# Cross-attention block followed by shared and top-two routed expert layers

A Trainium2 kernel in raw Bass, and a series of changes to it. Each change is traced through the code, then its result is given.

The kernel walks eight pairs of sequences through four units each: the tensor engine issues masked scores, probability transposes and value matmuls, while the steps listed in `PLAN` prepare the projections of the next pair and the router logits of the previous one. Those steps alternate between the two PSUM banks of `step_bank`; the tensor engine raises `xb_ready`, the scalar engine makes the high part and raises `xb_hi`, and the vector engine, or the scalar engine for v and r, raises `xb_free` when the bank has been read. The vector engine also runs the softmax shift, normalisation, residual and layer-norm statistics, and GPSIMD computes the reciprocal standard deviations. Afterwards the tokens are ranked by expert and scattered to DRAM, and shared and routed tiles run through a feed-forward pipeline whose weights sit in a ring of three places. All ordering between engines comes from explicit semaphore counts.

## The inputs

The reference program's inputs, by name, type and shape:

~~~text
x: float32 [16, 128, 256]
ctx_1024: float32 [16, 128, 256]
mask_Bx1x1xS2_ik0: int32 [16, 1, 1, 128]
mask_1x1xSxS2_ik0: int32 [1, 1, 128, 128]
L0_xattn_Wq: float32 [256, 256]
L0_xattn_bq: float32 [256]
L0_xattn_Wk: float32 [256, 256]
L0_xattn_bk: float32 [256]
L0_xattn_Wv: float32 [256, 256]
L0_xattn_bv: float32 [256]
L0_ffn_Ws1: float32 [256, 1024]
L0_ffn_bs1: float32 [1024]
L0_ffn_Ws2: float32 [512, 256]
L0_ffn_bs2: float32 [256]
L0_ffn_We1: float32 [12, 256, 1536]
L0_ffn_be1: float32 [12, 1536]
L0_ffn_We2: float32 [12, 768, 256]
L0_ffn_be2: float32 [12, 256]
L0_ffn_Wr: float32 [256, 12]
L0_ffn_br: float32 [12]
~~~

## The kernel

This version passes the check below. Parts that the changes do not touch are left out, as marked.

~~~python
import concourse.bass as bass
from concourse import mybir
P = 128
B, S, D = 16, 128, 256
H, HD = 16, 16
N = B * S
PAIRS = B // 2
E = 12
HR, HS = 3 * D, 2 * D
KC = D // P
TAU = 1.5
EPS = 1e-5
FILL = -1e30
TILES = N // P
SLOTS = (2 * N + (P - 1) * E + (E - 2)) // P
RING = 3
W1R, W2R = KC * 2 * HR, (HR // P) * D
W1S, W2S = KC * 2 * HS, (HS // P) * D
SLOT_W = 2 * (W1R + W2R)
VW = 2 * HD
ROWS = E + 2
BW = 2 * HR + D
SHARED_ROW, V_ROW = E, E + 1
C_ID, C_UP = 0, P
C_LOQ = 2 * P
C_LOB = C_LOQ + 1
C_ROW = C_LOB + 1
C_RANK = C_ROW + 1
C_SLOT = C_RANK + E
C_STEP = C_SLOT + SLOTS
C_ALL = C_STEP + E - 1
def build(nc, x_d, ctx_d, pad_d, sub_d, wq_d, wk_d, wv_d, bq_d, bk_d, bias_d, ws1_d, ws2_d, w1_d,
# ... lines 33 to 35 left out
    ALU, ACT, AX = mybir.AluOpType, mybir.ActivationFunctionType, mybir.AxisListType
    vec, act, pool, pe_ = nc.vector, nc.scalar, nc.gpsimd, nc.tensor
    xn2_dram = nc.dram_tensor("xn2_dram", (N, D), f32, kind="Internal").ap()
    rows_in = nc.dram_tensor("rows_in", (SLOTS * P, D), f32, kind="Internal").ap()
    rows_out = nc.dram_tensor("rows_out", (SLOTS * P, D), f32, kind="Internal").ap()
    at = [((nc.sbuf_base + 63) // 64) * 64]
    def size(shape, dt):
        n = 1
        for k in shape[1:]:
            n *= k
        return n * (2 if dt == bf16 else 4)
    offset_of = {}
    def put(name, shape, dt, where=at):
        t = nc.alloc_sbuf_tensor_at(name, shape, dt, offset=where[0])
        offset_of[name] = where[0]
        where[0] += (size(shape, dt) + 31) // 32 * 32
        return t
# ... lines 53 to 161 left out
    slot_r = put("slot_r", [P, SLOTS], f32, rt)
    assert rt[0] <= nc.sbuf_top
    ga = [ring_at]
    gath = put("gath", [P, TILES, 2, D], f32, ga)
    ident = const[:, C_ID:C_ID + P]
    ps_s = nc.alloc_psum_tensor("ps_s", [P, 4, 512], f32)
    ps_t = nc.alloc_psum_tensor("ps_t", [P, 2, 512], f32)
    ps_o = nc.alloc_psum_tensor("ps_o", [P, 512], f32)
    ps_x = nc.alloc_psum_tensor("ps_x", [P, 512], f32)
    step_bank = [ps_x[:, :], ps_t[:, 1, :]]
    assert len(step_bank) == 2
    def sem(name):
        return nc.alloc_semaphore(name)
    const_in, x_in, x_rest_in, ctx_in, wq_in, wk_in, wv_in = map(sem, (
        "const_in", "x_in", "x_rest_in", "ctx_in", "wq_in", "wk_in", "wv_in"))
    bias_in, mask_in, misc_in, zero_out, shared_in = map(sem, (
        "bias_in", "mask_in", "misc_in", "zero_out", "shared_in"))
    consts_ready, masks_ready, w_hi, w_ready, bias_cut_done, bias_ready = map(sem, (
        "consts_ready", "masks_ready", "w_hi", "w_ready", "bias_cut_done", "bias_ready"))
    scores_ready, shifted, maxed, exp_done, pt_ready, pt_copied, pv_done, normed = map(sem, (
        "scores_ready", "shifted", "maxed", "exp_done", "pt_ready", "pt_copied", "pv_done", "normed"))
    ot_copied, ot_ready = sem("ot_copied"), sem("ot_ready")
    xb_ready, xb_hi, xb_free, ln1_var, ln1_rs, ln2_var, ln2_rs, xn1_ready, xn2_ready, xn2_saved = map(sem, (
        "xb_ready", "xb_hi", "xb_free", "ln1_var", "ln1_rs", "ln2_var", "ln2_rs", "xn1_ready",
        "xn2_ready", "xn2_saved"))
    vstep, mstep, nstep, ln1_bn, pstep, pstep2, pconv = map(sem, (
        "vstep", "mstep", "nstep", "ln1_bn", "pstep", "pstep2", "pconv"))
    zero_ready = sem("zero_ready")
    chosen_ready, ranks_ready, tables_ready, rows_ready, scattered, ex_ready, gap_ready = map(sem, (
        "chosen_ready", "ranks_ready", "tables_ready", "rows_ready", "scattered", "ex_ready", "gap_ready"))
    xrow_in, xt_ready, xt_hi, xt_lo = map(sem, ("xrow_in", "xt_ready", "xt_hi", "xt_lo"))
    up_ready = [sem("up_ready0"), sem("up_ready1")]
    gelu_done = [sem("gelu_done0"), sem("gelu_done1")]
    hid_done = [sem("hid_done0"), sem("hid_done1")]
    ht_ready = [sem("ht_ready0"), sem("ht_ready1")]
    ht_hi = [sem("ht_hi0"), sem("ht_hi1")]
    ht_lo = [sem("ht_lo0"), sem("ht_lo1")]
    y_ready, y_done, y_out, sel_up_ready, sel_down_ready = map(sem, (
        "y_ready", "y_done", "y_out", "sel_up_ready", "sel_down_ready"))
    raw1_in, raw2_in, conv_hi, converted = map(sem, ("raw1_in", "raw2_in", "conv_hi", "converted"))
    gathered = [sem(f"gathered{t}") for t in range(TILES)]
    combined, stored = sem("combined"), sem("stored")
    PLAN = [["cT", "k0"], ["v", "xT"], ["r", "k1", "q0"], ["l", "q1"]]
    PROJ = [s for unit in PLAN for s in unit if s not in "rl"]
    HI = [s for s in PROJ if s != "v"]
    def steps(n, first, last):
        return [s for s in PLAN[n] if (s not in "rl" or not first) and (s in "rl" or not last)]
    def before(p, n, k, first, last):
        base = len(PROJ) if first else 9 * p + 5
        return base + sum(len(steps(m, first, last)) for m in range(n)) + k
    def index_of(s, p, first, last):
        n = [s in unit for unit in PLAN].index(True)
        return before(p, n, steps(n, first, last).index(s), first, last)
    def each_pair(eng, body):
        body(0, 0, True, False)
        with eng.Fori(0, (PAIRS - 4) // 2) as i:
            body(i * 2 + 1, 1, False, False)
            body(i * 2 + 2, 0, False, False)
        body(PAIRS - 3, 1, False, False)
        body(PAIRS - 2, 0, False, False)
        body(PAIRS - 1, 1, False, True)
    UNITS = 4 * PAIRS
    PAIR_STEPS_END = 9 * (PAIRS - 1) + 5 + 2
    block = nc.Block()
    with block:
        @block.sync
        def _(sp):
# ... lines 229 to 242 left out
            def load_ctx(pp):
                sp.dma_start(cbuf[:, :, :], ctx_d[bass.ds(pp * 2 * P, 2 * P), :]
                             .rearrange("(t p) d -> p t d", p=P)).then_inc(ctx_in, 16)
            sp.wait_ge(xb_ready, PROJ.index("cT") + 1)
            load_ctx(1)
            def save_xn2(q):
                sp.wait_ge(xn2_ready, q + 1)
                sp.dma_start(xn2_all[:, bass.ds(q * 2 * D, 2 * D)], xn2p[:, :, :].rearrange("p t d -> p (t d)")).then_inc(xn2_saved, 16)
                sp.dma_start(xn2_dram[bass.ds(q * 2 * P, 2 * P), :].rearrange("(t p) d -> p t d", p=P),
                             xn2p[:, :, :]).then_inc(xn2_saved, 16)
            def pair(p, par, first, last):
                if not last:
                    sp.wait_ge(xb_ready, index_of("cT", p, first, last) + 1)
                    load_ctx(p + 2)
                if not first:
                    save_xn2(p - 1)
# ... lines 259 to 266 left out
            def load_row(src, t, s):
                if not (isinstance(t, int) and t == 0):
                    sp.wait_ge(xt_ready, t)
                sp.dma_start(xrow[:, :], src[bass.ds(s * P, P), :]).then_inc(xrow_in, 16)
            sp.wait_ge(xn2_saved, 32 * PAIRS)
            load_row(xn2_dram, 0, 0)
            with sp.Fori(1, TILES) as s:
                load_row(xn2_dram, s, s)
            sp.wait_ge(scattered, 16 * 2 * TILES)
            def store_y(s):
                sp.wait_ge(y_done, TILES + s + 1)
                sp.dma_start(rows_out[bass.ds(s * P, P), :], y_row[:, :]).then_inc(y_out, 16)
            for s in range(3):
                load_row(rows_in, s + TILES, s)
            with sp.Fori(3, SLOTS) as s:
                store_y(s - 3)
                load_row(rows_in, s + TILES, s)
# ... lines 284 to 286 left out
                sp.wait_ge(combined, 2 * (t + 1))
                sp.dma_start(out_d[t * P:(t + 1) * P, :], x_all[:, t * D:(t + 1) * D]).then_inc(stored, 16)
            sp.wait_ge(stored, 16 * TILES)
        @block.tensor
        def _(pe):
            def transposes(dst, src, n):
                for c in range(KC):
                    for b in range(n):
                        last = pe_.transpose(dst[:, (c * n + b) * P:(c * n + b + 1) * P],
                                             src[:, b, c * P:(c + 1) * P], ident)
                return last
            def step(s, pp, par, idx, bank):
                before_it = idx - (0 if s == "k0" else 1)
                if not (isinstance(before_it, int) and before_it <= 0):
                    pe.wait_ge(xb_free, before_it)
                ps = step_bank[bank]
                if s == "xT":
                    pe.wait_ge(xn1_ready, pp + 1)
                    last = transposes(ps, xn1, 2)
                elif s == "cT":
                    pe.wait_ge(ctx_in, 16 * (pp + 1))
                    last = transposes(ps, cbuf, 2)
                elif s[0] in "qk":
                    wh, wl, a = (wqh, wql, 0) if s[0] == "q" else (wkh, wkl, 1)
                    for gg in range(2):
                        cols = slice((2 * int(s[1]) + gg) * P, (2 * int(s[1]) + gg + 1) * P)
                        n = 0
                        for w, t in ((wh, aTh), (wh, aTl), (wl, aTh)):
                            for c in range(KC):
                                last = pe_.matmul(ps[:, gg * 256:(gg + 1) * 256], w[:, c, cols], t[a][:, c, :],
                                                  start=n == 0, stop=n == 5)
                                n += 1
                else:
                    for b in range(2):
                        n = 0
                        for t, w in ((aTh, wvh), (aTh, wvl), (aTl, wvh)):
                            for c in range(KC):
                                pe_.matmul(ps[:, b * D:(b + 1) * D], t[1][:, c, b * P:(b + 1) * P], w[:, c, :],
                                           start=n == 0, stop=False)
                                n += 1
                        last = pe_.matmul(ps[:, b * D:(b + 1) * D], sel_v[:, :], bias_tab[:, 0:D],
                                          start=False, stop=True)
                last.then_inc(xb_ready, 1)
            def router(s, q, idx, bank):
                pe.wait_ge(xb_free, idx - (1 if s == "r" else 0))
                ps = step_bank[bank]
                if s == "r":
                    pe.wait_ge(xn2_ready, q + 1)
                    last = transposes(ps, xn2p, 2)
                else:
                    for b in range(2):
                        for c in range(KC):
                            last = pe_.matmul(ps[:, b * E:(b + 1) * E], xn2T[:, c, b * P:(b + 1) * P], wr[:, c, :],
                                              start=c == 0, stop=c == KC - 1)
                last.then_inc(xb_ready, 1)
            def scores(p, par, n):
                b, u = n // 2, n % 2
                U = p * 4 + n
                if not (isinstance(p, int) and p == 0 and n < 2):
                    pe.wait_ge(shifted, U - 1)
                for jj in range(2):
                    j = 2 * u + jj
                    pe_.matmul(ps_s[:, j, :].rearrange("p (g t) -> p g t", g=4), ident_b[:, :],
                               mask_b[:, bass.ds(p * 2 + b, 1), :].broadcast_to([P, 4, P]), start=True, stop=False)
                for jj in range(2):
                    j = 2 * u + jj
# ... lines 353 to 359 left out
            def prob_transposes(U, n, jj):
                pe.wait_ge(exp_done, U + 1)
                if not (isinstance(U, int) and U == 0 and jj == 0):
                    pe.wait_ge(pt_copied, 2 * U + jj)
                for g in range(4):
                    last = pe_.transpose(ps_t[:, 0, g * P:(g + 1) * P], prob[n % 2][:, jj, g, :], ident)
                last.then_inc(pt_ready, 1)
            def values(U, n, par, batch, jj):
                b, u = n // 2, n % 2
                pe.wait_ge(pt_copied, 2 * U + jj + 1)
                if u == 0 and jj == 0 and not (isinstance(batch, int) and batch == 0):
                    pe.wait_ge(normed, batch)
                for g in range(4):
                    h = 4 * g + 2 * u + jj
# ... lines 374 to 377 left out
            def out_transposes(batch):
                pe.wait_ge(ot_copied, batch + 1)
                for g in range(4):
                    last = pe_.transpose(ps_o[:, g * P:(g + 1) * P], outT[:, g * P:(g + 1) * P], ident)
                last.then_inc(ot_ready, 1)
# ... lines 383 to 388 left out
            pe.wait_ge(misc_in, 16 * 4)
            def pair(p, par, first, last):
                for n in range(4):
                    if n == 0:
                        pe.wait_ge(xb_free, before(p, 0, 0, first, last))
                    scores(p, par, n)
                    rest = list(enumerate(steps(n, first, last)))
                    prev = not (first and n == 0)
                    pn, ppar, pbatch = (n - 1) % 4, par if n else 1 - par, p * 2 + (n - 1) // 2
                    def next_step():
                        if rest:
                            k, st = rest.pop(0)
                            idx, bank = before(p, n, k, first, last), before(par, n, k, first, last) % 2
                            if st in ("r", "l"):
                                router(st, p - 1, idx, bank)
                            else:
                                step(st, p + 1, 1 - par, idx, bank)
                    if prev:
                        prob_transposes(p * 4 + n - 1, pn, 0)
                    next_step()
                    if prev:
                        prob_transposes(p * 4 + n - 1, pn, 1)
                        values(p * 4 + n - 1, pn, ppar, pbatch, 0)
                    next_step()
                    if prev:
                        values(p * 4 + n - 1, pn, ppar, pbatch, 1)
                    next_step()
                    if n % 2 == 0 and prev:
                        out_transposes(pbatch)
# ... lines 418 to 423 left out
            router("l", PAIRS - 1, PAIR_STEPS_END + 1, (PAIR_STEPS_END + 1) % 2)
            def up(t, s, u, routed, place):
                half_w = (HR if routed else HS) // 2
                w1 = W1R if routed else W1S
# ... lines 428 to 445 left out
                last.then_inc(up_ready[u], 1)
            def weights(place, a, width):
                return ring[:, bass.ds(place, 1), a:a + width].rearrange("p o n -> p (o n)")
            def hid_transposes(t, u, routed):
                nch = (HR if routed else HS) // 2 // P
                pe.wait_ge(hid_done[u], t + 1)
                if not (isinstance(t, int) and t == 0):
                    pe.wait_ge(ht_lo[u], t)
                for c in range(nch):
                    last = pe_.transpose(ps_t[:, u, c * P:(c + 1) * P], hid[u][:, c * P:(c + 1) * P], ident)
                last.then_inc(ht_ready[u], 1)
            def x_transposes(t):
# ... lines 458 to 462 left out
                last.then_inc(xt_ready, 1)
            def down(t, s, routed, place):
                nch = (HR if routed else HS) // 2 // P
                w1 = W1R if routed else W1S
                w2 = W2R if routed else W2S
                pe.wait_ge(ht_lo[0], t + 1)
                pe.wait_ge(ht_lo[1], t + 1)
                if routed:
                    pe.wait_ge(sel_down_ready, s + 1)
                if not (isinstance(t, int) and t == 0):
                    pe.wait_ge(y_done, t)
                n = 0
                for u in range(2):
                    for c in range(nch):
                        for h, off in ((hTh, 2 * w1), (hTh, 2 * w1 + w2), (hTl, 2 * w1)):
                            a = off + (u * nch + c) * D
                            pe_.matmul(ps_o[:, 0:D], h[u][:, c, :], weights(place, a, D), start=n == 0, stop=False)
                            n += 1
                sel = sel_down if routed else sel_s
                lo_col = 2 * HR if routed else 2 * HS
                pe_.matmul(ps_o[:, 0:D], sel[:, :], bias_tab[:, lo_col:lo_col + D], start=False, stop=True)\
                    .then_inc(y_ready, 1)
# ... lines 485 to 495 left out
            pe.wait_ge(rows_ready, 1)
            pe.wait_ge(xb_free, PAIR_STEPS_END + 2)
            pe.wait_ge(conv_hi, 1)
            pe.wait_ge(converted, 1)
            x_transposes(0)
            def tile(t, s, routed, place, prev, prev_routed=None, last=False):
                if prev is not None:
                    hid_transposes(t - 1, 0, prev_routed)
                up(t, s, 0, routed, place)
                if prev is not None:
                    hid_transposes(t - 1, 1, prev_routed)
                up(t, s, 1, routed, place)
                if not last:
                    x_transposes(t + 1)
                if prev is not None:
                    down(t - 1, s - 1, prev_routed, prev)
            def ring_place(s):
                return pe.value_load(tab_ring[0:1, bass.ds(s, 1)], min_val=0, max_val=RING - 1)
            def expert_ready(s):
                need = pe.value_load(tab_need[0:1, bass.ds(s, 1)], min_val=2, max_val=E + 1)
                pe.wait_ge(converted, need)
            SH = RING - 1
            TURN = 3
            assert (TILES - 1) % TURN == 0
            tile(0, 0, False, SH, None)
            with pe.Fori(0, (TILES - 1) // TURN) as i:
                for k in range(TURN):
                    s = i * TURN + (k + 1)
                    tile(s, s, False, SH, SH, False)
            pe.wait_ge(tables_ready, 1)
            place = ring_place(0)
            expert_ready(0)
            tile(TILES, 0, True, place, SH, False)
            turns = (SLOTS - 2) // TURN
            with pe.Fori(0, turns) as i:
                prev = ring_place(i * TURN)
                for k in range(TURN):
                    s = i * TURN + (k + 1)
                    place = ring_place(s)
                    expert_ready(s)
                    tile(s + TILES, s, True, place, prev, True)
                    prev = place
            prev = ring_place(turns * TURN)
            for s in range(turns * TURN + 1, SLOTS):
                place = ring_place(s)
                expert_ready(s)
                tile(s + TILES, s, True, place, prev, True, s == SLOTS - 1)
                prev = place
            hid_transposes(TILES + SLOTS - 1, 0, True)
            hid_transposes(TILES + SLOTS - 1, 1, True)
            down(TILES + SLOTS - 1, SLOTS - 1, True, place)
        @block.scalar
        def _(sc):
            sc.dma_start(bias_raw[:, :], bias_d).then_inc(bias_in, 16)
            sc.dma_start(pad_b[:, :], pad_d.partition_broadcast(P)).then_inc(mask_in, 16)
            sc.dma_start(sub_b[:, :], sub_d).then_inc(mask_in, 16)
            sc.dma_start(bqs[:, :], bq_d).then_inc(misc_in, 16)
            sc.dma_start(bks[:, :], bk_d).then_inc(misc_in, 16)
            sc.dma_start(wr[:, :, :], wr_d.rearrange("(c p) n -> p c n", p=P)).then_inc(misc_in, 16)
            sc.dma_start(br[:, :], br_d.partition_broadcast(P)).then_inc(misc_in, 16)
# ... lines 556 to 566 left out
            def step(s, pp, par, idx, bank):
                ps = step_bank[bank]
                sc.wait_ge(xb_ready, idx + 1)
                if s in ("xT", "cT"):
                    act.activation(aTh[s == "cT"][:, :, :], ps[:, :].rearrange("p (c n) -> p c n", c=KC),
                                   ACT.Identity).then_inc(xb_hi, 1)
                elif s[0] in "qk":
                    for gg in range(2):
                        g = 2 * int(s[1]) + gg
                        src = ps[:, gg * 256:(gg + 1) * 256]
                        if s[0] == "q":
                            last = act.activation(q_cut[:, g, :], src, ACT.Identity, bias=bqc[:, g:g + 1],
                                                  scale=const[:, C_LOQ:C_LOQ + 1])
                        else:
                            last = act.activation(k_hi[par][:, g, :], src, ACT.Identity, bias=bks[:, g:g + 1])
                    last.then_inc(xb_hi, 1)
                else:
                    sc.wait_ge(xb_free, idx)
                    act.activation(v_sb[par][:, :, :, 0:HD],
                                   ps[:, :].rearrange("p (b h d) -> p b h d", b=2, h=H), ACT.Identity)\
                        .then_inc(xb_free, 1)
            EXP_AT = 1
            def prob_copy(U, jj):
                sc.wait_ge(pt_ready, 2 * U + jj + 1)
                if not (isinstance(U, int) and U == 0):
                    sc.wait_ge(pv_done, 2 * U + jj - 1)
                act.activation(probT[:, jj, :, :], ps_t[:, 0, :].rearrange("p (g t) -> p g t", g=4),
                               ACT.Identity).then_inc(pt_copied, 1)
            def out_copy(batch):
                sc.wait_ge(pv_done, batch * 4 + 4)
                act.activation(outT[:, :], ps_o[:, :], ACT.Identity).then_inc(ot_copied, 1)
            def exp(U, n):
                sc.wait_ge(shifted, U + 1)
                act.activation(prob[n % 2][:, :, :, :], prob[n % 2][:, :, :, :], ACT.Exp, scale=1.0 / HD ** 0.5)\
                    .then_inc(exp_done, 1)
            def router(s, idx, bank):
                if s == "r":
                    ps = step_bank[bank]
                    sc.wait_ge(xb_ready, idx + 1)
                    sc.wait_ge(xb_free, idx)
                    act.activation(xn2T[:, :, :], ps[:, :].rearrange("p (c n) -> p c n", c=KC), ACT.Identity)\
                        .then_inc(xb_free, 1)
            for k, s in enumerate(PROJ):
                step(s, 0, 0, k, k % 2)
            def pair(p, par, first, last):
                for n in range(4):
                    U = p * 4 + n - 1
                    rest = list(enumerate(steps(n, first, last)))
                    prev = not (first and n == 0)
                    def next_step():
                        if rest:
                            k, st = rest.pop(0)
                            idx, bank = before(p, n, k, first, last), before(par, n, k, first, last) % 2
                            if st in "rl":
                                router(st, idx, bank)
                            else:
                                step(st, p + 1, 1 - par, idx, bank)
                    if prev:
                        prob_copy(U, 0)
                    next_step()
                    if prev:
                        prob_copy(U, 1)
                    if EXP_AT == 1:
                        exp(p * 4 + n, n)
                    next_step()
                    if EXP_AT == 2:
                        exp(p * 4 + n, n)
                    if n % 2 == 0 and prev:
                        out_copy(p * 2 + (n - 1) // 2)
                    next_step()
# ... lines 637 to 657 left out
            def x_hi(t):
                sc.wait_ge(xt_ready, t + 1)
                if not (isinstance(t, int) and t == 0):
                    sc.wait_ge(up_ready[1], t)
                act.activation(xTh[:, :, :], ps_x[:, 0:D].rearrange("p (c n) -> p c n", c=KC), ACT.Identity)\
                    .then_inc(xt_hi, 1)
            def pick_up(s):
                if not (isinstance(s, int) and s == 0):
                    sc.wait_ge(up_ready[1], s + TILES)
                act.activation(sel_up[:, :], sel_ind[:, bass.ds(s, 1)].broadcast_to([2 * ROWS, P]), ACT.Identity)\
                    .then_inc(sel_up_ready, 1)
            def pick_down(s):
                if not (isinstance(s, int) and s == 0):
                    sc.wait_ge(y_ready, s + TILES)
                act.activation(sel_down[:, :], sel_ind[:, bass.ds(s, 1)].broadcast_to([2 * ROWS, P]), ACT.Identity)\
                    .then_inc(sel_down_ready, 1)
            def tile(t, s, routed, prev_routed=None, last=False):
                if prev_routed is not None:
                    hid_hi(t - 1, 0, prev_routed)
                gelu(t, 0, routed)
                if prev_routed is not None:
                    hid_hi(t - 1, 1, prev_routed)
                    if prev_routed:
                        pick_down(s - 1)
                gelu(t, 1, routed)
                if not last:
                    x_hi(t + 1)
                    if routed:
                        pick_up(s + 1)
# ... lines 687 to 700 left out
        def _(ve):
            own_steps = [0]
            def chain(ins):
                own_steps[0] += 1
                ins.then_inc(vstep, 1)
                ve.wait_ge(vstep, own_steps[0])
# ... lines 707 to 728 left out
            vec.tensor_tensor(bias_tab[:, :], bias_raw[:, :], bias_cut[:, :].bitcast(f32), ALU.subtract)\
                .then_inc(bias_ready, 1)
            def ln1_stats(pp):
                for b in range(2):
                    vec.bn_stats(bn1[:, b, :], x_all[:, bass.ds((pp * 2 + b) * D, D)]).then_inc(ln1_bn, 1)
                ve.wait_ge(ln1_bn, pp * 2 + 2)
                vec.memset(tick[:, :], 0.0)
                for b in range(2):
                    last = vec.bn_aggr(mv1[:, b, :], bn1[:, b, :])
                last.then_inc(ln1_var, 1)
            def ln1_apply(pp):
                ve.wait_ge(ln1_rs, pp + 1)
                for b in range(2):
                    last = vec.tensor_scalar(xn1[:, b, :], x_all[:, bass.ds((pp * 2 + b) * D, D)], mv1[:, b, 0:1],
                                             rs1[:, b:b + 1], ALU.subtract, ALU.mult)
                last.then_inc(xn1_ready, 1)
            ve.wait_ge(x_in, 16)
            ln1_stats(0)
            for n, (lo, raw, hi) in enumerate(((wql, wq_raw, wqh), (wkl, wk_raw, wkh), (wvl, wv_raw, wvh))):
                ve.wait_ge(w_hi, n + 1)
                vec.tensor_tensor(lo[:, :, :], raw[:, :, :], hi[:, :, :].bitcast(f32), ALU.subtract).then_inc(w_ready, 1)
                if n == 0:
                    ln1_apply(0)
            def step(s, pp, par, idx, hi_idx, bank):
                ps = step_bank[bank]
                if s in HI:
                    ve.wait_ge(xb_hi, hi_idx + 1)
                if s in ("xT", "cT"):
                    a = int(s == "cT")
                    vec.tensor_tensor(aTl[a][:, :, :], ps[:, :].rearrange("p (c n) -> p c n", c=KC),
                                      aTh[a][:, :, :].bitcast(f32), ALU.subtract).then_inc(xb_free, 1)
                elif s[0] in "qk":
                    for gg in range(2):
                        g = 2 * int(s[1]) + gg
                        src = ps[:, gg * 256:(gg + 1) * 256]
                        if s[0] == "q":
                            last = vec.scalar_tensor_tensor(q_st[par][:, g, :], src, bqs[:, g:g + 1],
                                                            q_cut[:, g, :].bitcast(f32), ALU.add, ALU.subtract)
                        else:
                            last = vec.scalar_tensor_tensor(k_lo[par][:, g, :], src, bks[:, g:g + 1],
                                                            k_hi[par][:, g, :].bitcast(f32), ALU.add, ALU.subtract)
                    last.then_inc(xb_free, 1)
            def router(s, q, idx, bank):
                ps = step_bank[bank]
                if s == "l":
                    ve.wait_ge(xb_ready, idx + 1)
                    vec.tensor_tensor(logits[:, bass.ds(q * 2, 2), :], ps[:, 0:2 * E].rearrange("p (t e) -> p t e", e=E),
                                      br[:, :].rearrange("p (o e) -> p o e", o=1).broadcast_to([P, 2, E]), ALU.add)\
                        .then_inc(xb_free, 1)
            for k, s in enumerate(PROJ):
                step(s, 0, 0, k, HI.index(s) if s in HI else 0, k % 2)
# ... lines 780 to 784 left out
            vec.tensor_scalar(keep[:, :, :].rearrange("p b t -> p (b t)"), pad_b[:, :], 0.0, None, ALU.not_equal)\
                .then_inc(mstep, 1)
            vec.tensor_scalar(keep_s[:, :], sub_b[:, :], 0.0, None, ALU.not_equal).then_inc(mstep, 1)
            ve.wait_ge(mstep, 4)
            ve.wait_ge(bias_ready, 1)
# ... lines 790 to 792 left out
            ve.wait_ge(mstep, 5)
            vec.tensor_scalar(mask_b[:, :, :], keep[:, :, :], -FILL, FILL, ALU.mult, ALU.add).then_inc(masks_ready, 1)
            ve.wait_ge(x_rest_in, 16)
            def softmax_shift(U, n):
                u = n % 2
                ve.wait_ge(scores_ready, U + 1)
                src = ps_s[:, 2 * u:2 * u + 2, :].rearrange("p j (g t) -> p j g t", g=4)
                if not (isinstance(U, int) and U == 0):
                    ve.wait_ge(shifted, U)
                vec.tensor_reduce(nmax[:, :, :], src, AX.X, ALU.max, negate=True).then_inc(maxed, 1)
                ve.wait_ge(maxed, U + 1)
                if not (isinstance(U, int) and U < 2):
                    ve.wait_ge(pt_ready, 2 * (U - 1))
                vec.tensor_tensor(prob[n % 2][:, :, :, :], src,
                                  nmax[:, :, :].rearrange("p j (g o) -> p j g o", o=1).broadcast_to([P, 2, 4, P]), ALU.add)\
                    .then_inc(shifted, 1)
            def norm(p, b):
                ve.wait_ge(ot_ready, p * 2 + b + 1)
                o = ps_o[:, :].rearrange("p (h d) -> p h d", d=VW)
                vec.reciprocal(rden[:, :], o[:, :, HD]).then_inc(nstep, 1)
                ve.wait_ge(nstep, (p * 2 + b) * 3 + 1)
                vec.tensor_tensor(att[:, :].rearrange("p (h d) -> p h d", d=HD), o[:, :, 0:HD],
                                  rden[:, :].rearrange("p (h o) -> p h o", o=1).broadcast_to([P, H, HD]), ALU.mult)\
                    .then_inc(nstep, 1)
                ve.wait_ge(nstep, (p * 2 + b) * 3 + 2)
                xs = x_all[:, bass.ds((p * 2 + b) * D, D)]
                vec.tensor_tensor(xs, xs, att[:, :], ALU.add).then_inc(normed, 1)
                ve.wait_ge(normed, p * 2 + b + 1)
                vec.memset(tick[:, :], 0.0)
                vec.bn_stats(bn2[:, b, :], xs).then_inc(nstep, 1)
                if b == 1:
                    ve.wait_ge(nstep, (p * 2 + b) * 3 + 3)
                    vec.memset(tick[:, :], 0.0)
                    for i in range(2):
                        last = vec.bn_aggr(mv2[:, i, :], bn2[:, i, :])
                    last.then_inc(ln2_var, 1)
            def ln2_apply(q):
                ve.wait_ge(ln2_rs, q + 1)
                if not (isinstance(q, int) and q == 0):
                    ve.wait_ge(xn2_saved, q * 32)
                for b in range(2):
                    last = vec.tensor_scalar(xn2p[:, b, :], x_all[:, bass.ds((q * 2 + b) * D, D)], mv2[:, b, 0:1],
                                             rs2[:, b:b + 1], ALU.subtract, ALU.mult)
                last.then_inc(xn2_ready, 1)
            def pair(p, par, first, last):
                for n in range(4):
                    softmax_shift(p * 4 + n, n)
                    for k, st in enumerate(steps(n, first, last) or [None]):
                        idx = before(p, n, k, first, last)
                        bank = before(par, n, k, first, last) % 2
                        if st in ("r", "l"):
                            router(st, p - 1, idx, bank)
                        elif st:
                            step(st, p + 1, 1 - par, idx, (p + 1) * len(HI) + (HI.index(st) if st in HI else 0), bank)
                    if n == 0 and not first:
                        norm(p - 1, 1)
                    if n == 1 and not first:
                        ln2_apply(p - 1)
                    if n == 1 and not last and not (isinstance(p, int) and p + 2 >= PAIRS):
                        ln1_stats(p + 2)
                    if n == 2:
                        norm(p, 0)
                    if n == 3 and not last and not (isinstance(p, int) and p + 2 >= PAIRS):
                        ve.wait_ge(xb_ready, index_of("xT", p, first, last) + 1)
                        ln1_apply(p + 2)
            each_pair(ve, pair)
            norm(PAIRS - 1, 1)
            ln2_apply(PAIRS - 1)
            router("l", PAIRS - 1, PAIR_STEPS_END + 1, (PAIR_STEPS_END + 1) % 2)
            base_steps = own_steps[0]
            three = [P, TILES, E]
            def over_experts(a):
                return a.rearrange("p (t o) -> p t o", o=1).broadcast_to(three)
            rank = const[:, C_RANK:C_RANK + E].rearrange("p (o e) -> p o e", o=1).broadcast_to(three)
            ve.wait_ge(xb_free, PAIR_STEPS_END + 2)
            chain(vec.tensor_scalar(lg[:, :, :], logits[:, :, :], 1.0 / TAU, None, ALU.mult))
            for k, pick in ((0, pick1), (1, pick2)):
                chain(vec.tensor_reduce(top[:, k, :], lg[:, :, :], AX.X, ALU.max))
                chain(vec.tensor_tensor(eq[:, :, :], lg[:, :, :], over_experts(top[:, k, :]), ALU.is_equal))
                chain(vec.tensor_tensor(eq[:, :, :], eq[:, :, :], rank, ALU.mult))
                chain(vec.tensor_reduce(best[:, :], eq[:, :, :], AX.X, ALU.max))
                chain(vec.tensor_tensor(pick[:, :, :], rank, over_experts(best[:, :]), ALU.is_equal))
                if k == 0:
                    chain(vec.scalar_tensor_tensor(lg[:, :, :], pick[:, :, :], FILL, lg[:, :, :], ALU.mult, ALU.add))
            vec.tensor_tensor(ex[:, :], top[:, 1, :], top[:, 0, :], ALU.subtract).then_inc(gap_ready, 1)
            vec.tensor_tensor(chosen[:, :, :], pick1[:, :, :], pick2[:, :, :], ALU.add).then_inc(chosen_ready, 1)
            ve.wait_ge(ranks_ready, 1)
            tot = ps_o[:, TILES * E:(TILES + 1) * E]
            vec.memset(ones_e[:, :], 1.0)
            chain(vec.tensor_scalar(cnt_i[:, :], tot, float(P - 1), None, ALU.add))
            chain(vec.tensor_scalar(cnt_s[:, :], cnt_i[:, :], 7, None, ALU.logical_shift_right))
            chain(vec.tensor_scalar(tiles_e[:, :], cnt_s[:, :], 1.0, None, ALU.max))
# ... lines 885 to 921 left out
            def hid_lo(t, u, routed):
                nch = (HR if routed else HS) // 2 // P
                ve.wait_ge(ht_hi[u], t + 1)
                vec.tensor_tensor(hTl[u][:, 0:nch, :], ps_t[:, u, 0:nch * P].rearrange("p (c n) -> p c n", c=nch),
                                  hTh[u][:, 0:nch, :].bitcast(f32), ALU.subtract).then_inc(ht_lo[u], 1)
            def x_lo(t):
                ve.wait_ge(xt_hi, t + 1)
                vec.tensor_tensor(xTl[:, :, :], ps_x[:, 0:D].rearrange("p (c n) -> p c n", c=KC),
                                  xTh[:, :, :].bitcast(f32), ALU.subtract).then_inc(xt_lo, 1)
            def y_copy(t, s, routed):
# ... lines 932 to 936 left out
                else:
                    a = x_all[:, bass.ds(s * D, D)]
                    vec.tensor_tensor(a, ps_o[:, 0:D], a, ALU.add).then_inc(y_done, 1)
            def tile(t, s, routed, prev_routed=None, last=False):
                if prev_routed is not None:
                    hid_lo(t - 1, 0, prev_routed)
                gate(t, 0, routed)
                if prev_routed is not None:
                    hid_lo(t - 1, 1, prev_routed)
                gate(t, 1, routed)
                if not last:
                    x_lo(t + 1)
                if prev_routed is not None:
                    y_copy(t - 1, s - 1 if routed == prev_routed else TILES - 1, prev_routed)
# ... lines 951 to 969 left out
        def _(gp):
            def rstd(var_sem, out_sem, mv, ve_t, rs_t, q, step_sem):
                gp.wait_ge(var_sem, q + 1)
                pool.tensor_tensor(ve_t[:, :], mv[:, :, 1], eps[:, :], ALU.add).then_inc(step_sem, 1)
                gp.wait_ge(step_sem, q + 1)
                pool.tensor_tensor(rs_t[:, :], ve_t[:, :], half[:, :], ALU.pow).then_inc(out_sem, 1)
            def convert(src, hi_ap, lo_ap, count):
                pool.tensor_scalar(hi_ap, src, 1.0, 0.0, ALU.mult, ALU.add).then_inc(conv_hi, 1)
                gp.wait_ge(conv_hi, count)
                return pool.tensor_tensor(lo_ap, src, hi_ap.bitcast(f32), ALU.subtract)
# ... lines 980 to 983 left out
            SH = RING - 1
            convert(stage1[:, 0:W1S], ring[:, SH, 0:W1S], ring[:, SH, W1S:2 * W1S], 1)
            convert(stage2[:, 0:W2S], ring[:, SH, 2 * W1S:2 * W1S + W2S],
                    ring[:, SH, 2 * W1S + W2S:2 * W1S + 2 * W2S], 2).then_inc(converted, 1)
            def load_raw1(e):
                gp.dma_start(stage1[:, :].rearrange("p (c n) -> p c n", c=KC),
                             w1_d[e, :, :].rearrange("(c p) n -> p c n", p=P)).then_inc(raw1_in, 16)
            def load_raw2(e):
                gp.dma_start(stage2[:, :].rearrange("p (c n) -> p c n", n=D),
                             w2_d[e, :, :].rearrange("(c p) n -> p c n", p=P)).then_inc(raw2_in, 16)
            gp.wait_ge(converted, 1)
            load_raw1(0)
            load_raw2(0)
            def pair(p, par, first, last):
                if not first:
                    rstd(ln2_var, ln2_rs, mv2, ve2, rs2, p - 1, pstep2)
                if not last and not (isinstance(p, int) and p + 2 >= PAIRS):
                    rstd(ln1_var, ln1_rs, mv1, ve1, rs1, p + 2, pstep)
# ... lines 1002 to 1016 left out
            gp.wait_ge(pv_done, 2 * UNITS)
            gp.wait_ge(normed, B)
            gp.wait_ge(xb_free, PAIR_STEPS_END + 2)
            expert(0)
            gp.wait_ge(rows_ready, 1)
            gp.wait_ge(zero_out, 16)
            gp.wait_ge(xn2_saved, 32 * PAIRS)
            for t in range(TILES):
                for k in range(2):
                    gp.indirect_dma_start(
                        out=rows_in, out_offset=bass.IndirectOffsetOnAxis(ap=idx_top[:, k, t:t + 1], axis=0),
                        in_=xn2_all[:, t * D:(t + 1) * D], in_offset=None).then_inc(scattered, 16)
            expert(1)
            gp.wait_ge(tables_ready, 1)
# ... lines 1031 to 1046 left out
def kernel(**inputs):
# ... lines 1048 to 1051 left out
    def arr(name):
        return np.ascontiguousarray(inputs[name])
    def heads(w):
        v = w.reshape(w.shape[:-1] + (4, 4, 1, HD))
        return np.ascontiguousarray(np.broadcast_to(v, w.shape[:-1] + (4, 4, 2, HD)))
# ... lines 1057 to 1085 left out
    args = [nc.dram_tensor(f"in_{n}", a.shape, mybir.dt.from_np(a.dtype), kind="ExternalInput").ap()
            for n, a in arrays.items()]
    out = nc.dram_tensor("out_0", (N, D), mybir.dt.float32, kind="ExternalOutput").ap()
# ... lines 1089 to 1092 left out
~~~

## The check

Each version is built for the chip and then run in the instruction-level simulator with its race detector on. The run must end, and the outputs must be finite and agree with the reference within bounds. A version can fail by a data race (a PSUM bank conflict among them), a semaphore race, a deadlock, NaN or inf, wrong values, a read of memory that it has not written, or a refusal by the build. The simulator fills memory that was never written with NaN and refuses most reads of bytes that still belong to an earlier tile.

## Change 1, to the kernel above

~~~diff
--- before.py
+++ after.py
@@ -201,7 +201,7 @@
     raw1_in, raw2_in, conv_hi, converted = map(sem, ("raw1_in", "raw2_in", "conv_hi", "converted"))
     gathered = [sem(f"gathered{t}") for t in range(TILES)]
     combined, stored = sem("combined"), sem("stored")
-    PLAN = [["cT", "k0"], ["v", "xT"], ["r", "k1", "q0"], ["l", "q1"]]
+    PLAN = [["cT", "v"], ["xT", "k0"], ["r", "k1", "q0"], ["l", "q1"]]
     PROJ = [s for unit in PLAN for s in unit if s not in "rl"]
     HI = [s for s in PROJ if s != "v"]
     def steps(n, first, last):
~~~

The change edits PLAN so that v follows cT in the first unit and xT precedes k0 in the second, leaving the waits in step and router as they were. Two things are to be checked: whether the v matmuls start only after cT's aTh[1] and aTl[1] are both written, and whether xb_free still counts steps in order with v second.

`PROJ` now begins cT, v, xT, k0, so in the opening run v has `idx` 1. In the tensor engine's `step`, `before_it = idx - (0 if s == "k0" else 1)` gives 0, and the test `before_it <= 0` skips the wait. The v branch then reads `t[1][:, c, b * P:(b + 1) * P]`, with `aTh` as the first `t`. `aTh[1]` is written by the scalar engine's cT activation, which waits for `xb_ready` >= 1, the increment on cT's last transpose; `aTl[1]` follows later from the vector engine. Nothing in `step` holds the tensor engine between that transpose and the v matmul.

The count itself stays in order. The scalar copy of v waits `sc.wait_ge(xb_free, idx)`, so cT makes 1 and v makes 2, and xT's vector increment follows an `xb_hi` that the FIFO scalar engine raises after v.

The fault is therefore the missing wait. In pair 0, too, v has `idx` 8 and waits only for 7, which leaves cT out. In the opening run the first v matmul takes `aTh[1]` before anything has been stored there.

Verdict: it reads memory that it has not written, or goes out of bounds.

Result: the version read memory that it had not written, or went out of bounds.

~~~text
RuntimeError: Attempt to read data for sbuf tensor aTh1_107 (id: 64) accessed memory that's uninitialized
~~~

## Change 2, to the kernel above

~~~diff
--- before.py
+++ after.py
@@ -821,7 +821,7 @@
                 vec.memset(tick[:, :], 0.0)
                 vec.bn_stats(bn2[:, b, :], xs).then_inc(nstep, 1)
                 if b == 1:
-                    ve.wait_ge(nstep, (p * 2 + b) * 3 + 3)
+                    ve.wait_ge(nstep, (p * 2 + b) * 2 + 2)
                     vec.memset(tick[:, :], 0.0)
                     for i in range(2):
                         last = vec.bn_aggr(mv2[:, i, :], bn2[:, i, :])
~~~

The change lowers the nstep threshold awaited before the bn_aggr pair in norm from (p * 2 + b) * 3 + 3 to (p * 2 + b) * 2 + 2. Two things are to be checked: whether the new threshold is reached only after bn_stats has written bn2[:, 1, :], and whether bn2[:, 0, :] from the earlier norm call is complete when bn_aggr reads it.

Each `norm` call raises `nstep` three times: at `vec.reciprocal`, at the multiply into `att` and at `vec.bn_stats`. For p = 0, b = 1 the count starts at 3, and `ve.wait_ge(nstep, (p * 2 + b) * 3 + 2)` has already required 5. The new threshold is 1 * 2 + 2 = 4, so it is met before `bn_stats` is issued and holds back nothing. `bn2[:, 0, :]` is complete: the call's first `nstep` wait, for 4, needs all three increments of the earlier call.

What breaks first is `tick`. `vec.memset(tick[:, :], 0.0)` follows the `normed` wait, then comes `bn_stats`, then the second memset of `tick`. The only wait between the two writes is the one for 4, which covers no instruction issued after the first write, so they are unordered: a data race. The `bn_aggr` read of `bn2[:, 1, :]` lacks the same cover, but is issued after that memset.

On a chip both memsets store 0.0, and the Trainium skill ("VectorE: DVE Perf Modes") measures that one intervening vector op removes a stale same-engine read; the rule broken here is the detector's.

Verdict: it fails with a data race.

Result: the version failed with a data race.

~~~text
RaceCondition: Single-core race (core 0)
WRITE(tick_66) without proper synchronization with prior op WRITE(tick_66) which is DVE instruction #85, but this WRITE is only synchronized with DVE instructions through #84.
Prior Instruction I-5131 : DVE Memset wait:S[normed]>=R[DVE_tmp_5108] out=[dt.float32@tick_66_set:[[1, 128], [1, 1]]] mode=Const constant=0 
Current Instruction I-5138 : DVE Memset wait:S[nstep]>=R[DVE_tmp_5135] out=[dt.float32@tick_66_set:[[1, 128], [1, 1]]] mode=Const constant=0 
~~~

## Change 3, to the kernel above

~~~diff
--- before.py
+++ after.py
@@ -581,7 +581,6 @@
                             last = act.activation(k_hi[par][:, g, :], src, ACT.Identity, bias=bks[:, g:g + 1])
                     last.then_inc(xb_hi, 1)
                 else:
-                    sc.wait_ge(xb_free, idx)
                     act.activation(v_sb[par][:, :, :, 0:HD],
                                    ps[:, :].rearrange("p (b h d) -> p b h d", b=2, h=H), ACT.Identity)\
                         .then_inc(xb_free, 1)
~~~

The change removes the scalar engine's wait on xb_free before it copies v's PSUM bank into v_sb. Two things are to be checked: whether the values matmuls have finished with v_sb[par] before it is overwritten, and whether the xb_free count that xT awaits still implies that the vector engine has finished reading k0's bank.

In pair p the v step fills `v_sb[1 - par]`. The tensor engine's last `values` call with that parity is for unit 3 of pair p - 1, issued in unit 0 of pair p, ahead of v in unit 1. Matmuls complete in program order, and the copy still waits `sc.wait_ge(xb_ready, idx + 1)`, so `v_sb` has no reader left.

In the opening run cT, k0, v and xT have indices 0 to 3. k0 and xT share bank 1, `ps_t[:, 1, :]`, and xT waits for `xb_free` >= 2, meant to say that cT and k0 are freed. k0's increment comes from the vector engine, after `xb_hi` reaches 2 and both `scalar_tensor_tensor` passes have read the bank. v's increment comes from the scalar engine, which now needs only `xb_ready` >= 3, and the v matmuls need only `xb_free` >= 1.

With cT counted, either increment can make the 2 that xT awaits: a semaphore race. If v's arrives first, the transposes write bank 1 while the vector engine reads k0 there, which the Trainium skill ("PSUM — Partial Sum Buffer") lists as a bank collision.

Verdict: it fails with a semaphore race.

Result: the version failed with a semaphore race.

~~~text
SemaphoreRace: Activation (I-4314) increments semaphore 130:xb_free from 2 to 3 and is not ordered after PE (I-400)'s wait for it >= 2, which can be met by DVE (I-4977) (incremented it to 2) and also by this update: on hardware the wait may pass after either.
~~~

## Change 4, to the kernel above

~~~diff
--- before.py
+++ after.py
@@ -526,21 +526,13 @@
             place = ring_place(0)
             expert_ready(0)
             tile(TILES, 0, True, place, SH, False)
-            turns = (SLOTS - 2) // TURN
-            with pe.Fori(0, turns) as i:
-                prev = ring_place(i * TURN)
-                for k in range(TURN):
-                    s = i * TURN + (k + 1)
-                    place = ring_place(s)
-                    expert_ready(s)
-                    tile(s + TILES, s, True, place, prev, True)
-                    prev = place
-            prev = ring_place(turns * TURN)
-            for s in range(turns * TURN + 1, SLOTS):
-                place = ring_place(s)
+            with pe.Fori(1, SLOTS - 1) as s:
+                prev, place = ring_place(s - 1), ring_place(s)
                 expert_ready(s)
-                tile(s + TILES, s, True, place, prev, True, s == SLOTS - 1)
-                prev = place
+                tile(s + TILES, s, True, place, prev, True)
+            prev, place = ring_place(SLOTS - 2), ring_place(SLOTS - 1)
+            expert_ready(SLOTS - 1)
+            tile(TILES + SLOTS - 1, SLOTS - 1, True, place, prev, True, True)
             hid_transposes(TILES + SLOTS - 1, 0, True)
             hid_transposes(TILES + SLOTS - 1, 1, True)
             down(TILES + SLOTS - 1, SLOTS - 1, True, place)
@@ -603,7 +595,6 @@
                 if s == "r":
                     ps = step_bank[bank]
                     sc.wait_ge(xb_ready, idx + 1)
-                    sc.wait_ge(xb_free, idx)
                     act.activation(xn2T[:, :, :], ps[:, :].rearrange("p (c n) -> p c n", c=KC), ACT.Identity)\
                         .then_inc(xb_free, 1)
             for k, s in enumerate(PROJ):
~~~

The change rolls the tensor engine's routed-tile loop from three tiles per turn to one, and removes the scalar engine's xb_free wait before router step r. Two things are to be checked: whether xb_free increments from r and the preceding step stay ordered without that wait, and whether every slot gets the right place, prev and converted count.

In pair 1 the indices are v 16, xT 17, r 18, k1 19, and k1 waits for `xb_free` >= 18, which must include xT. On the vector engine, unit 1 runs xT's `step`, which raises `xb_free`, and then `ln2_apply(p - 1)`, which raises `xn2_ready`. The tensor engine's r waits `pe.wait_ge(xn2_ready, q + 1)`, and the scalar copy waits for r's `xb_ready`. The vector queue is strict FIFO (the Trainium skill, "PSUM — Partial Sum Buffer"), so xT's increment precedes r's without the removed wait. In the last pair r is 68, behind q1 at 67, whose increment precedes `ln2_apply(6)`. The closing r, 70, comes behind l at 69, whose increment precedes `ln2_apply(7)`. After r, k1's vector increment needs an `xb_hi` raised later in the FIFO scalar queue; where l follows r directly, its matmuls wait for `xb_free` >= `idx`, past r.

`SLOTS` is 5630 // 128 = 43. Slot 0 keeps its own call, `pe.Fori(1, SLOTS - 1)` covers 1 to 41, and the closing call takes 42 with `last` True. Each pass loads `ring_place(s - 1)` and `ring_place(s)` and calls `expert_ready(s)` before `tile`, so place, previous place and awaited `converted` count belong to that slot. The final `down` receives the place of slot 42.

Verdict: it passes the check.

Result: the version passed the check.

## Change 5, to the kernel above

~~~diff
--- before.py
+++ after.py
@@ -181,6 +181,7 @@
     scores_ready, shifted, maxed, exp_done, pt_ready, pt_copied, pv_done, normed = map(sem, (
         "scores_ready", "shifted", "maxed", "exp_done", "pt_ready", "pt_copied", "pv_done", "normed"))
     ot_copied, ot_ready = sem("ot_copied"), sem("ot_ready")
+    added = sem("added")
     xb_ready, xb_hi, xb_free, ln1_var, ln1_rs, ln2_var, ln2_rs, xn1_ready, xn2_ready, xn2_saved = map(sem, (
         "xb_ready", "xb_hi", "xb_free", "ln1_var", "ln1_rs", "ln2_var", "ln2_rs", "xn1_ready",
         "xn2_ready", "xn2_saved"))
@@ -201,7 +202,7 @@
     raw1_in, raw2_in, conv_hi, converted = map(sem, ("raw1_in", "raw2_in", "conv_hi", "converted"))
     gathered = [sem(f"gathered{t}") for t in range(TILES)]
     combined, stored = sem("combined"), sem("stored")
-    PLAN = [["cT", "k0"], ["v", "xT"], ["r", "k1", "q0"], ["l", "q1"]]
+    PLAN = [["cT", "xT", "k0"], ["v", "k1"], ["r", "q0"], ["q1", "l"]]
     PROJ = [s for unit in PLAN for s in unit if s not in "rl"]
     HI = [s for s in PROJ if s != "v"]
     def steps(n, first, last):
@@ -296,9 +297,8 @@
                                              src[:, b, c * P:(c + 1) * P], ident)
                 return last
             def step(s, pp, par, idx, bank):
-                before_it = idx - (0 if s == "k0" else 1)
-                if not (isinstance(before_it, int) and before_it <= 0):
-                    pe.wait_ge(xb_free, before_it)
+                if not (isinstance(idx, int) and idx < 2):
+                    pe.wait_ge(xb_free, idx - 1)
                 ps = step_bank[bank]
                 if s == "xT":
                     pe.wait_ge(xn1_ready, pp + 1)
@@ -328,7 +328,7 @@
                                           start=False, stop=True)
                 last.then_inc(xb_ready, 1)
             def router(s, q, idx, bank):
-                pe.wait_ge(xb_free, idx - (1 if s == "r" else 0))
+                pe.wait_ge(xb_free, idx - (0 if isinstance(idx, int) and idx == PAIR_STEPS_END + 1 else 1))
                 ps = step_bank[bank]
                 if s == "r":
                     pe.wait_ge(xn2_ready, q + 1)
@@ -810,18 +810,19 @@
                 ve.wait_ge(ot_ready, p * 2 + b + 1)
                 o = ps_o[:, :].rearrange("p (h d) -> p h d", d=VW)
                 vec.reciprocal(rden[:, :], o[:, :, HD]).then_inc(nstep, 1)
-                ve.wait_ge(nstep, (p * 2 + b) * 3 + 1)
+                ve.wait_ge(nstep, (p * 2 + b) * 2 + 1)
                 vec.tensor_tensor(att[:, :].rearrange("p (h d) -> p h d", d=HD), o[:, :, 0:HD],
                                   rden[:, :].rearrange("p (h o) -> p h o", o=1).broadcast_to([P, H, HD]), ALU.mult)\
-                    .then_inc(nstep, 1)
-                ve.wait_ge(nstep, (p * 2 + b) * 3 + 2)
+                    .then_inc(normed, 1)
+            def residual(p, b):
+                ve.wait_ge(normed, p * 2 + b + 1)
                 xs = x_all[:, bass.ds((p * 2 + b) * D, D)]
-                vec.tensor_tensor(xs, xs, att[:, :], ALU.add).then_inc(normed, 1)
-                ve.wait_ge(normed, p * 2 + b + 1)
+                vec.tensor_tensor(xs, xs, att[:, :], ALU.add).then_inc(added, 1)
+                ve.wait_ge(added, p * 2 + b + 1)
                 vec.memset(tick[:, :], 0.0)
                 vec.bn_stats(bn2[:, b, :], xs).then_inc(nstep, 1)
                 if b == 1:
-                    ve.wait_ge(nstep, (p * 2 + b) * 3 + 3)
+                    ve.wait_ge(nstep, (p * 2 + b) * 2 + 2)
                     vec.memset(tick[:, :], 0.0)
                     for i in range(2):
                         last = vec.bn_aggr(mv2[:, i, :], bn2[:, i, :])
@@ -837,26 +838,32 @@
             def pair(p, par, first, last):
                 for n in range(4):
                     softmax_shift(p * 4 + n, n)
-                    for k, st in enumerate(steps(n, first, last) or [None]):
+                    if n == 3:
+                        residual(p, 0)
+                    if n == 1 and not first:
+                        residual(p - 1, 1)
+                    further = not last and not (isinstance(p, int) and p + 2 >= PAIRS)
+                    for k, st in enumerate(steps(n, first, last)):
                         idx = before(p, n, k, first, last)
                         bank = before(par, n, k, first, last) % 2
                         if st in ("r", "l"):
                             router(st, p - 1, idx, bank)
-                        elif st:
+                        else:
                             step(st, p + 1, 1 - par, idx, (p + 1) * len(HI) + (HI.index(st) if st in HI else 0), bank)
+                        if n == 2 and k == 0 and further:
+                            ln1_stats(p + 2)
                     if n == 0 and not first:
                         norm(p - 1, 1)
                     if n == 1 and not first:
                         ln2_apply(p - 1)
-                    if n == 1 and not last and not (isinstance(p, int) and p + 2 >= PAIRS):
-                        ln1_stats(p + 2)
                     if n == 2:
                         norm(p, 0)
-                    if n == 3 and not last and not (isinstance(p, int) and p + 2 >= PAIRS):
+                    if n == 3 and further:
                         ve.wait_ge(xb_ready, index_of("xT", p, first, last) + 1)
                         ln1_apply(p + 2)
             each_pair(ve, pair)
             norm(PAIRS - 1, 1)
+            residual(PAIRS - 1, 1)
             ln2_apply(PAIRS - 1)
             router("l", PAIRS - 1, PAIR_STEPS_END + 1, (PAIR_STEPS_END + 1) % 2)
             base_steps = own_steps[0]
~~~

The change reorders PLAN, makes the tensor engine's xb_free waits nearly uniform, and splits residual out of norm with a new semaphore, added. Two things are to be checked: whether each l matmul, including the last pair's, follows r's write of xn2T, and whether each residual has read att before the next norm overwrites it.

Pair 1 numbers r 19, q0 20, q1 21, l 22, and its l waits for 21. r's scalar copy waits for `xb_free` >= 19, and q0's vector increment follows an `xb_hi` raised after r in the FIFO scalar queue, so 21 includes the write of `xn2T`. In the last pair only r 68 and l 69 remain, and l's wait for 68 omits r. There `prob_transposes(p * 4 + n - 1, pn, 0)` precedes l and waits for `exp_done` >= 31; the scalar engine issues r's copy before `exp` of unit 30, so the copy is complete. The closing l has `idx` 71, equal to `PAIR_STEPS_END + 1`, and waits for 71, past r at 70.

The vector engine alternates: `norm(p - 1, 1)` in unit 0, `residual(p - 1, 1)` in unit 1, `norm(p, 0)` in unit 2, `residual(p, 0)` in unit 3. Each `residual` waits for its own add through `added`, so `att` is read before the next `norm` is issued. The last `norm` is followed by its `residual`. With k = `p * 2 + b`, `nstep` reaches 2k + 1 at the reciprocal and 2k + 2 at `bn_stats`, matching the thresholds.

Verdict: it passes the check.

Result: the version passed the check.

## Change 6, on top of change 4

~~~diff
--- before.py
+++ after.py
@@ -515,13 +515,9 @@
                 need = pe.value_load(tab_need[0:1, bass.ds(s, 1)], min_val=2, max_val=E + 1)
                 pe.wait_ge(converted, need)
             SH = RING - 1
-            TURN = 3
-            assert (TILES - 1) % TURN == 0
             tile(0, 0, False, SH, None)
-            with pe.Fori(0, (TILES - 1) // TURN) as i:
-                for k in range(TURN):
-                    s = i * TURN + (k + 1)
-                    tile(s, s, False, SH, SH, False)
+            with pe.Fori(1, TILES) as s:
+                tile(s, s, False, SH, SH, False)
             pe.wait_ge(tables_ready, 1)
             place = ring_place(0)
             expert_ready(0)
@@ -595,6 +591,7 @@
                 if s == "r":
                     ps = step_bank[bank]
                     sc.wait_ge(xb_ready, idx + 1)
+                    sc.wait_ge(xb_free, idx)
                     act.activation(xn2T[:, :, :], ps[:, :].rearrange("p (c n) -> p c n", c=KC), ACT.Identity)\
                         .then_inc(xb_free, 1)
             for k, s in enumerate(PROJ):
~~~

The change rolls the tensor engine's shared-tile loop to one tile per iteration and puts back the scalar engine's xb_free wait before router step r. Two things are to be checked: whether tiles 1 to TILES - 1 each run once with matching semaphore counts, and whether the restored wait can be met at every r without a circular wait.

`TILES` is 2048 // 128 = 16. Tile 0 is called on its own, and `pe.Fori(1, TILES)` yields s = 1 to 15, the same 15 tiles that five turns of three covered. Each pass makes the call `tile(s, s, False, SH, SH, False)`. Inside it, `hid_transposes` for tile s - 1 waits for `hid_done[u]` >= s and `ht_lo[u]` >= s - 1, and `down` waits for `ht_lo` >= s and `y_done` >= s - 1. The loop ends with tile 15 pending, and `tile(TILES, 0, True, place, SH, False)` takes it as t - 1 = 15, so no count is skipped or repeated.

For r the scalar engine first waits for `xb_ready` >= `idx + 1`, then for `xb_free` >= `idx`. In pair 1 r is 18, behind xT at 17. The tensor engine issued r only after `xn2_ready`, which the vector engine raises in `ln2_apply`, behind xT's increment in its strict FIFO queue. v's increment, and any earlier r's, sits ahead in the FIFO scalar queue. In the last pair r is 68, and q1 at 67 was freed before `ln2_apply(6)`. The closing r, 70, comes behind l at 69, freed before `ln2_apply(7)`. The count is already there when the wait is reached, so it closes no circle.

Verdict: it passes the check.

Result: the version passed the check.

## Change 7, on top of change 5

~~~diff
--- before.py
+++ after.py
@@ -856,14 +856,15 @@
                         norm(p - 1, 1)
                     if n == 1 and not first:
                         ln2_apply(p - 1)
+                    if n == 1 and not last and not (isinstance(p, int) and p + 2 >= PAIRS):
+                        ln1_stats(p + 2)
                     if n == 2:
                         norm(p, 0)
-                    if n == 3 and further:
+                    if n == 3 and not last and not (isinstance(p, int) and p + 2 >= PAIRS):
                         ve.wait_ge(xb_ready, index_of("xT", p, first, last) + 1)
                         ln1_apply(p + 2)
             each_pair(ve, pair)
             norm(PAIRS - 1, 1)
-            residual(PAIRS - 1, 1)
             ln2_apply(PAIRS - 1)
             router("l", PAIRS - 1, PAIR_STEPS_END + 1, (PAIR_STEPS_END + 1) % 2)
             base_steps = own_steps[0]
~~~

The change adds an ln1_stats call in unit 1 beside the one in unit 2, writes out the condition on ln1_apply, and drops the residual call after each_pair. Two things are to be checked: whether ln1_stats runs once per pair, as the ln1_bn and ln1_var thresholds assume, and whether ln2_var reaches the count needed by the last ln2_apply.

In pair 0, p is the integer 0, so `further` and the written-out condition both hold. Unit 1 now calls `ln1_stats(2)`, and unit 2 calls it again after its first step, q0. Every call makes two `bn_stats` writes to `bn1`, each raising `ln1_bn`, then waits `ve.wait_ge(ln1_bn, pp * 2 + 2)`, which is 6 for pp = 2, and reads `bn1` in `bn_aggr`.

The first call already required 6. The second call asks for 6 again, so the wait is met before its own two `bn_stats` run. No wait that covers those writes of `bn1` stands between them and the `bn_aggr` reads: a data race in pair 0. The counts are also shifted for good, since `ln1_var` rises twice for one pair and GPSIMD's `gp.wait_ge(var_sem, q + 1)` for a later pair can pass on the surplus.

The dropped call is a second fault. `ln2_var` rises only in `residual` with b = 1, called for p - 1 = 0 to 6, so it ends at 7, while `ln2_apply(7)` needs an `ln2_rs` of 8 that `rstd` gives only after `ln2_var` >= 8. That wait comes after all pairs, so the race is met first.

Verdict: it fails with a data race.

Result: the version failed with a data race.

~~~text
RaceCondition: Single-core race (core 0)
READ(bn1_68) without proper synchronization with prior op WRITE(bn1_68) which is DVE instruction #66, but this READ is only synchronized with DVE instructions through #62.
Prior Instruction I-5051 : DVE BNStats out=[dt.float32@bn1_68_set:[[12, 128], [1, 6]]] in=[dt.float32@x_all_49_set+1024:[[4096, 128], [1, 256]]]  update:S[ln1_bn]++1
Current Instruction I-5055 : DVE BNStatsAggregate out=[dt.float32@mv1_69_set:[[4, 128], [1, 2]]] in=[dt.float32@bn1_68_set:[[12, 128], [1, 6]]] 
~~~

## Change 8, to the kernel above

~~~diff
--- before.py
+++ after.py
@@ -181,6 +181,8 @@
     scores_ready, shifted, maxed, exp_done, pt_ready, pt_copied, pv_done, normed = map(sem, (
         "scores_ready", "shifted", "maxed", "exp_done", "pt_ready", "pt_copied", "pv_done", "normed"))
     ot_copied, ot_ready = sem("ot_copied"), sem("ot_ready")
+    added, idents_ready, setup_ready = sem("added"), sem("idents_ready"), sem("setup_ready")
+    v_ones = sem("v_ones")
     xb_ready, xb_hi, xb_free, ln1_var, ln1_rs, ln2_var, ln2_rs, xn1_ready, xn2_ready, xn2_saved = map(sem, (
         "xb_ready", "xb_hi", "xb_free", "ln1_var", "ln1_rs", "ln2_var", "ln2_rs", "xn1_ready",
         "xn2_ready", "xn2_saved"))
@@ -201,7 +203,7 @@
     raw1_in, raw2_in, conv_hi, converted = map(sem, ("raw1_in", "raw2_in", "conv_hi", "converted"))
     gathered = [sem(f"gathered{t}") for t in range(TILES)]
     combined, stored = sem("combined"), sem("stored")
-    PLAN = [["cT", "k0"], ["v", "xT"], ["r", "k1", "q0"], ["l", "q1"]]
+    PLAN = [["cT", "xT", "k0"], ["v", "k1"], ["r", "q0"], ["q1", "l"]]
     PROJ = [s for unit in PLAN for s in unit if s not in "rl"]
     HI = [s for s in PROJ if s != "v"]
     def steps(n, first, last):
~~~

The change reorders PLAN, placing xT and k0 after cT, k1 after v, and q1 before l, and allocates four semaphores that nothing shown uses. Two things are to be checked: whether the unchanged xb_free waits in step and router still cover each step's operands and bank, and whether the new order leaves no circular wait among the engines.

The opening indices are cT 0, xT 1, k0 2, v 3, k1 4, q0 5, q1 6. k0 waits for 2, so both cT and xT, with their `aTh` and `aTl`, are written. v, k1, q0 and q1 wait for 2, 3, 4 and 5, each past the step two earlier, the last user of its bank. In pair 1, r 19 waits for 18, past v, and l 22 waits for 22, past r's copy into `xn2T`; in the last pair l 69 waits for 69, past r 68. Scalar increments for v and r wait for `xb_free` >= `idx`, and the next vector increment needs a later `xb_hi` or, where l follows r directly, matmuls that wait past r, so counts run in order.

In unit 3, l now waits for q1 just ahead; q1's matmuls are issued already, and neither its scalar nor its vector part needs l. In unit 0, k0 waits for xT, which the scalar engine handles before `out_copy`, while `out_copy` needs only value matmuls issued before k0. From pair 1 on, xT's `xn1_ready` count comes from `ln1_apply(p + 1)` in unit 3 of pair p - 1, whose `xb_ready` wait is for that pair's xT. No circle closes.

Verdict: it passes the check.

Result: the version passed the check.

## Change 9, on top of change 4

~~~diff
--- before.py
+++ after.py
@@ -573,7 +573,6 @@
                             last = act.activation(k_hi[par][:, g, :], src, ACT.Identity, bias=bks[:, g:g + 1])
                     last.then_inc(xb_hi, 1)
                 else:
-                    sc.wait_ge(xb_free, idx)
                     act.activation(v_sb[par][:, :, :, 0:HD],
                                    ps[:, :].rearrange("p (b h d) -> p b h d", b=2, h=H), ACT.Identity)\
                         .then_inc(xb_free, 1)
~~~

The change removes the scalar engine's xb_free wait before the v copy, in a version whose router step r already lacks that wait. Two things are to be checked: whether k0's xb_free increment always precedes v's, so that xT cannot overwrite a bank still being read, and whether v_sb[par] has no remaining reader when v is copied.

The opening run takes cT, k0, v, xT as indices 0 to 3. k0's `idx` of 1 and xT's of 3 both select `step_bank[1]`, which is `ps_t[:, 1, :]`. The tensor engine issues xT's transposes after `xb_free` >= 2. k0 is counted by the vector engine, once `xb_hi` >= 2 has let its two `scalar_tensor_tensor` reads of the bank run. v is counted by the scalar engine, whose copy now waits only for `xb_ready` >= 3; the v matmuls behind it need only `xb_free` >= 1, which cT supplies.

No line orders v's increment after k0's. Either can take the count from 1 to 2, so xT's wait no longer says that k0's bank has been read: a semaphore race on `xb_free`. If v counts first, xT's transposes overwrite k0's products while `k_lo` is being formed from them.

`v_sb` is not at fault. The last `values` call on `v_sb[1 - par]` is issued in unit 0, before v in unit 1, and matmuls complete in program order, so `xb_ready` for v covers it. The r step is not reached in the opening run.

Verdict: it fails with a semaphore race.

Result: the version failed with a semaphore race.

~~~text
SemaphoreRace: Activation (I-3264) increments semaphore 130:xb_free from 2 to 3 and is not ordered after PE (I-400)'s wait for it >= 2, which can be met by DVE (I-3921) (incremented it to 2) and also by this update: on hardware the wait may pass after either.
~~~
